# A change to a kernel

A Trainium2 kernel in Tile for eight cores. Each change is traced through the code before it is run; then its result is given, and at the end why.

## The inputs

From the reference program:

~~~python
kernel_name = 'mk_perceiver_d1_seqx_r2_924c67'
~~~

The reference program's inputs, by name, type and shape, before any split over the cores:

~~~text
x: bfloat16 [16, 128, 512]
ctx_1024: bfloat16 [16, 2048, 512]
L0_xattn_wq: bfloat16 [512, 512]
L0_xattn_bq: bfloat16 [512]
L0_xattn_wk: bfloat16 [512, 512]
L0_xattn_bk: bfloat16 [512]
L0_xattn_wv: bfloat16 [512, 512]
L0_xattn_bv: bfloat16 [512]
L0_xattn_wo: bfloat16 [512, 512]
L0_xattn_bo: bfloat16 [512]
L0_attn_ln1_scale: bfloat16 [512]
L0_attn_ln1_bias: bfloat16 [512]
L0_attn_wq: bfloat16 [512, 16, 32]
L0_attn_wk: bfloat16 [512, 16, 32]
L0_attn_wv: bfloat16 [512, 16, 32]
L0_attn_wo: bfloat16 [16, 32, 512]
L0_attn_ln2_scale: bfloat16 [512]
L0_attn_ln2_bias: bfloat16 [512]
L0_attn_w1: bfloat16 [512, 2048]
L0_attn_b1: bfloat16 [2048]
L0_attn_w2: bfloat16 [2048, 512]
L0_attn_b2: bfloat16 [512]
L0_ffn_w_gate: bfloat16 [1408, 512]
L0_ffn_w_up: bfloat16 [1408, 512]
L0_ffn_w_down: bfloat16 [512, 1408]
~~~

## The kernel

This version passes the check below. Lines that stand in the diff are not repeated here, as marked.

~~~python
import concourse.bass as bass
import concourse.tile as tile
from concourse import mybir
F32 = mybir.dt.float32
BF = mybir.dt.bfloat16
# ... lines 6 to 11 stand in the diff
S = 2048
SCALE = 1.0 / (32.0 ** 0.5)
C6 = (1.0 / 6.0) * (1.0 + 2.0 ** -22)
def input_shard_spec():
    return {
        "x": (ALLC, None, None),
        "ctx_1024": (ALLC, None, None),
        "L0_ffn_w_gate": (ALLC, None),
        "L0_ffn_w_up": (ALLC, None),
        "L0_ffn_w_down": (ALLC, None),
    }
def kernel(tc, ins, outs):
    nc = tc.nc
    out = outs[0]
    V, A, P, T, SY = nc.vector, nc.scalar, nc.gpsimd, nc.tensor, nc.sync
    from contextlib import ExitStack
    with ExitStack() as st:
        sb = st.enter_context(tc.sbuf_pool(name="sb", bufs=1))
        sb2 = st.enter_context(tc.sbuf_pool(name="sb2", bufs=2))
        sbc = st.enter_context(tc.sbuf_pool(name="sbc", bufs=8))
        ps_s = st.enter_context(tc.psum_pool(name="ps_s", bufs=1))
        ps_o = st.enter_context(tc.psum_pool(name="ps_o", bufs=2))
# ... lines 34 to 80 stand in the diff
        dsh = wsh[0:64, 2048:3456]
# ... lines 82 to 100 stand in the diff
            SY.dma_start(out=t[:], in_=ins["L0_attn_w1"][:, c * 512:(c + 1) * 512].rearrange("(k p) n -> p k n", p=128))
            w1.append(t)
        for c in range(4):
            t = sbc.tile([128, 4, 512], BF, name="ctxraw")
# ... lines 105 to 113 stand in the diff
        def ln_stats(src, tag):
            st6 = sb2.tile([128, 6], F32, name="st6")
            V.bn_stats(st6[:], src)
            mv = sb2.tile([128, 2], F32, name="mv")
            V.bn_aggr(mv[:], st6[:])
            return mv
        def rstd_of(mv, specs, tag):
            n = len(specs)
            ve = sb2.tile([128, n], F32, name="ve")
            for i, (m, a) in enumerate(specs):
                V.tensor_scalar(out=ve[:, i:i + 1], in0=mv[:, 1:2], scalar1=m, scalar2=a, op0=ALU.mult, op1=ALU.add)
# ... lines 125 to 135 stand in the diff
            am = sb2.tile([npart, nb], F32, name="q_am")
            V.tensor_reduce(out=am[:], in_=s3, axis=AX.X, op=ALU.max, apply_absolute_value=True)
            sc = sb2.tile([npart, nb], F32, name="q_sc")
            V.tensor_scalar(out=sc[:], in0=am[:], scalar1=C6, scalar2=1e-12, op0=ALU.mult, op1=ALU.max)
            inv = sb2.tile([npart, nb], F32, name="q_inv")
            V.reciprocal(inv[:], sc[:])
            bc = lambda t: t[:].unsqueeze(2).broadcast_to([npart, nb, 16])
            return s3, bc(sc), bc(inv)
        def quant(src, npart, n, dst, a, m):
            s3, sc, inv = quant_scale(src, npart, n)
            a3 = a.rearrange("p (b k) -> p b k", k=16)
            V.tensor_tensor(out=a3, in0=s3, in1=inv, op=ALU.mult)
            A.activation(out=m, in_=a, func=AF.Abs, scale=4194304.0)
            V.scalar_tensor_tensor(out=a, in0=m, scalar=6291456.0, in1=a, op0=ALU.max, op1=ALU.add)
            V.scalar_tensor_tensor(out=a, in0=m, scalar=6291456.0, in1=a, op0=ALU.max, op1=ALU.subtract)
            V.scalar_tensor_tensor(out=dst.rearrange("p (b k) -> p b k", k=16), in0=a3, scalar=-1.0,
                                   in1=sc, op0=ALU.mult, op1=ALU.mult)
        def quant_pool(src, npart, n, dst, a, m):
            s3, sc, inv = quant_scale(src, npart, n)
            a3 = a.rearrange("p (b k) -> p b k", k=16)
            P.tensor_tensor(out=a3, in0=s3, in1=inv, op=ALU.mult)
            A.activation(out=m, in_=a, func=AF.Abs, scale=4194304.0)
            P.tensor_scalar(out=m, in0=m, scalar1=6291456.0, scalar2=None, op0=ALU.max)
# ... lines 159 to 222 stand in the diff
            for bk in range(2):
                o4 = O[bk][:, 0:264].rearrange("p (s d) -> p s d", d=33)
                rl = sb2.tile([128, 8], F32, name="rl")
                V.reciprocal(rl[:], o4[:, :, 32])
                for rr in range(2):
                    V.tensor_tensor(out=d5[:, bk * 2 + rr], in0=o4[:, rr * 4:rr * 4 + 4, 0:32],
                                    in1=rl[:, rr * 4:rr * 4 + 4].unsqueeze(2).broadcast_to([128, 4, 32]), op=ALU.mult)
        wmine = sb.tile([128, 2112], BF, name="wmine")
        wall = sb.tile([128, 8, 2112], BF, name="wall")
# ... lines 232 to 293 stand in the diff
                pq = wt([128, 4, 128])
                for g in range(4):
                    for k in range(4):
                        T.matmul(pq[:, g, :], lhsT=w[:, k, g * 128:(g + 1) * 128], rhs=zT[:, k, :], start=(k == 0), stop=(k == 3))
# ... lines 298 to 320 stand in the diff
                    slot = rr * 4 + g
                    T.matmul(O[slot // 8][:, (slot % 8) * 33:(slot % 8) * 33 + 33], lhsT=am[:, rr, g, :], rhs=va[:, 4 * g + rr, :],
                             start=True, stop=True, skip_group_check=True)
            at = sbt.tile([128, 512], BF, name="ao_")
            heads_out(O, at[:])
# ... lines 326 to 350 stand in the diff
                pm = wt([128, 4, 128])
                for mi in range(4):
                    for k in range(4):
# ... lines 354 to 371 stand in the diff
            V.tensor_scalar(out=x3[:], in0=x2[:], scalar1=mv[:, 0:1], scalar2=r[:, 0:1], op0=ALU.subtract, op1=ALU.mult)
# ... lines 373 to 438 stand in the diff
~~~

## The check

Each version is built for the chip and then run in the instruction-level simulator with its race detector on. The run must end, and the outputs must be finite and agree with the reference within bounds. A version can fail by a data race, a semaphore race, a deadlock, NaN or inf, wrong values, a read of memory that it has not written, or a refusal by the build. The simulator fills memory that was never written with NaN and refuses most reads of bytes that still belong to an earlier tile. Tile gives a tile its slot at its first write; tiles of one tag take their slots in the order in which the code first writes them, while other ready work may be reordered; a deadlock over slots is found when the kernel is built. The race detector takes semaphore waits and drains, with what follows from them, as order. Queue order serves between TensorE's matmuls and transposes, except in the row-tile case below; on another engine it does not order a compute instruction's write after an earlier compute instruction's read, whatever the distance. It also counts as data races, when nothing orders them, two engines on one PSUM bank and 32-partition quadrant, reads included; two matmuls from different row tiles of one tiling mode into one bank and quadrant; and two Pool instructions in which different Q7 cores both read or both write the same 16 partitions, the cores being counted from each operand's start partition. A wait on an engine's compute instruction covers its earlier compute instructions. Most reads of SBUF or PSUM bytes last written under another tensor's name are refused, padding included.

## Change 1, to the kernel above

~~~diff
--- before.py
+++ after.py
@@ -6,6 +6,7 @@
 ALU = mybir.AluOpType
 AF = mybir.ActivationFunctionType
 AX = mybir.AxisListType
+ET = mybir.EngineType
 ALLC = ("core_a", "core_b", "hbm")
 GROUPS = [list(range(8))]
 NB = 2
@@ -34,47 +35,52 @@
         ps_w = st.enter_context(tc.psum_pool(name="ps_w", bufs=2))
         att = ExitStack()
         sb3 = att.enter_context(tc.sbuf_pool(name="sb3", bufs=2))
-        tp = [st.enter_context(tc.sbuf_pool(name="tpA", bufs=1)), None] if False else [None, None]
+        tp = [None, None]
+        ms = st.enter_context(tc.manual_schedule(engines={ET.PE, ET.Activation, ET.DVE, ET.Pool}))
         ident = sb.tile([128, 128], BF, name="ident")
-        V.memset(ident[:], 1.0)
+        P.memset(ident[:], 1.0)
         P.affine_select(out=ident[:], in_=ident[:], compare_op=ALU.is_equal, fill=0.0, base=0,
                         pattern=[[-1, 128]], channel_multiplier=1)
-        mask = sb.tile([128, 128], BF, name="mask")
-        V.memset(mask[:], 1.0)
-        P.affine_select(out=mask[:], in_=mask[:], compare_op=ALU.is_ge, fill=0.0, base=0,
+        mhalf = sb.tile([128, 2], F32, name="mhalf")
+        P.memset(mhalf[:], -0.5)
+        nmask = sb.tile([128, 128], BF, name="nmask")
+        P.memset(nmask[:], 0.0)
+        P.affine_select(out=nmask[:], in_=nmask[:], compare_op=ALU.is_ge, fill=-1e30, base=0,
                         pattern=[[1, 128]], channel_multiplier=-1)
-        mhalf = sb.tile([128, 2], F32, name="mhalf")
-        V.memset(mhalf[:], -0.5)
+        VVt = [sb3.tile([128, 4, 16, 33], BF, name=f"VV{i}") for i in range(2)]
+        for t in VVt:
+            P.memset(t[:, :, :, 32:33], 1.0)
         xs = sb.tile([128, NB, 512], BF, name="xs")
-        ctx_raw = [[], []]
-        def load_ctx(b, c, split=1):
-            src = ins["ctx_1024"][b, :, :].rearrange("(p n) h -> p n h", n=16)
+        ctx_raw = []
+        def load_ctx(n, split=1):
+            src = ins["ctx_1024"][n // 4, :, :].rearrange("(p n) h -> p n h", n=16)
             t = sbc.tile([128, 4, 512], BF, name="ctxraw")
             w = 4 // split
+            c = n % 4
             for i in range(split):
                 SY.dma_start(out=t[:, i * w:(i + 1) * w, :], in_=src[:, c * 4 + i * w:c * 4 + (i + 1) * w, :])
-            ctx_raw[b].append(t)
-        def load_w(key, kt, n, eng, rr=None):
-            t = sb.tile([128, kt, n], BF, name=dict(L0_attn_wo="w_L0_xattn_wq").get(key, "w_" + key))
+            ctx_raw.append(t)
+        def load_w(key, rr=None):
+            t = sb.tile([128, 4, 512], BF, name=dict(L0_attn_wo="w_L0_xattn_wq").get(key, "w_" + key))
             ap = ins[key]
             flat = ap.rearrange(rr) if rr else ap
-            eng.dma_start(out=t[:], in_=flat.rearrange("(k p) n -> p k n", p=128))
+            SY.dma_start(out=t[:], in_=flat.rearrange("(k p) n -> p k n", p=128))
             return t
-        load_ctx(0, 0, 2)
+        A.dma_start(out=xs[:], in_=ins["x"][:, :, :].rearrange("b p h -> p b h"))
+        load_ctx(0, 2)
         rows = sb.tile([44, 128], BF, name="rows")
         r0 = 0
         OFF = {}
-        A.dma_start(out=xs[:], in_=ins["x"][:, :, :].rearrange("b p h -> p b h"))
         for key, nr in [("L0_xattn_bq", 4), ("L0_xattn_bk", 4), ("L0_xattn_bv", 4), ("L0_attn_ln1_scale", 4),
                         ("L0_attn_ln1_bias", 4), ("L0_attn_ln2_scale", 4), ("L0_attn_ln2_bias", 4), ("L0_attn_b1", 16)]:
-            (A if r0 < 12 else P).dma_start(out=rows[r0:r0 + nr, :], in_=ins[key][:].rearrange("(g p) -> g p", p=128))
+            A.dma_start(out=rows[r0:r0 + nr, :], in_=ins[key][:].rearrange("(g p) -> g p", p=128))
             OFF[key] = r0
             r0 += nr
-        wk = load_w("L0_xattn_wk", 4, 512, SY)
-        wv = load_w("L0_xattn_wv", 4, 512, SY)
-        wq = load_w("L0_xattn_wq", 4, 512, SY)
-        for c in range(1, 4):
-            load_ctx(0, c)
+        wk = load_w("L0_xattn_wk")
+        wq = load_w("L0_xattn_wq")
+        wv = load_w("L0_xattn_wv")
+        for n in range(1, 4):
+            load_ctx(n)
         wsh = sb.tile([128, 4096], BF, name="gat")
         gsh = wsh[0:88, 0:1024].rearrange("p (j h) -> p j h", j=2)
         ush = wsh[0:88, 1024:2048].rearrange("p (j h) -> p j h", j=2)
@@ -82,19 +88,19 @@
         SY.dma_start(out=gsh, in_=ins["L0_ffn_w_gate"][:, :].rearrange("(p j) h -> p j h", j=2))
         SY.dma_start(out=ush, in_=ins["L0_ffn_w_up"][:, :].rearrange("(p j) h -> p j h", j=2))
         SY.dma_start(out=dsh, in_=ins["L0_ffn_w_down"][:, :])
-        load_ctx(1, 0)
-        wo = load_w("L0_xattn_wo", 4, 512, SY)
+        load_ctx(4)
+        load_ctx(5)
+        wo = load_w("L0_xattn_wo")
         bo_b = sb.tile([128, 512], BF, name="bo_b")
         SY.dma_start(out=bo_b[:], in_=ins["L0_xattn_bo"][:].unsqueeze(0).broadcast_to([128, 512]))
-        load_ctx(1, 1)
         b2_b = sb.tile([128, 512], BF, name="b2_b")
         SY.dma_start(out=b2_b[:], in_=ins["L0_attn_b2"][:].unsqueeze(0).broadcast_to([128, 512]))
-        aq = load_w("L0_attn_wq", 4, 512, SY, "d h m -> d (h m)")
-        ak = load_w("L0_attn_wk", 4, 512, SY, "d h m -> d (h m)")
-        av = load_w("L0_attn_wv", 4, 512, SY, "d h m -> d (h m)")
-        load_ctx(1, 2)
-        ao = load_w("L0_attn_wo", 4, 512, SY, "h m d -> (h m) d")
-        load_ctx(1, 3)
+        aq = load_w("L0_attn_wq", "d h m -> d (h m)")
+        ak = load_w("L0_attn_wk", "d h m -> d (h m)")
+        av = load_w("L0_attn_wv", "d h m -> d (h m)")
+        load_ctx(6)
+        load_ctx(7)
+        ao = load_w("L0_attn_wo", "h m d -> (h m) d")
         w1, w2 = [], []
         for c in range(4):
             t = sbc.tile([128, 4, 512], BF, name="ctxraw")
@@ -105,9 +111,6 @@
             SY.dma_start(out=t[:], in_=ins["L0_attn_w2"][c * 512:(c + 1) * 512, :].rearrange("(k p) n -> p k n", p=128))
             w2.append(t)
         cols = sb.tile([128, 44], F32, name="cols")
-        pt = ps_w.tile([128, 44], BF, name="pw")
-        T.transpose(pt[:], rows[:], ident[0:44, 0:44])
-        V.tensor_copy(cols[:], pt[:])
         def col(key, i):
             o = OFF[key] + i
             return cols[:, o:o + 1]
@@ -125,11 +128,6 @@
             r = sb2.tile([128, n], F32, name="rstd")
             P.tensor_tensor(out=r[:], in0=ve[:], in1=mhalf[:, 0:n], op=ALU.pow)
             return r
-        def transpose4(src, n=4):
-            p = ps_w.tile([128, n, 128], BF, name="pw")
-            for i in range(n):
-                T.transpose(p[:, i, :], src[:, i * 128:(i + 1) * 128], ident[:])
-            return p
         def quant_scale(src, npart, n):
             nb = n // 16
             s3 = src.rearrange("p (b k) -> p b k", k=16)
@@ -159,64 +157,85 @@
             P.tensor_tensor(out=a, in0=a, in1=m, op=ALU.add)
             P.tensor_tensor(out=a, in0=a, in1=m, op=ALU.subtract)
             P.tensor_tensor(out=dst.rearrange("p (b k) -> p b k", k=16), in0=a3, in1=sc, op=ALU.mult)
-        QT = []
-        for b in range(NB):
+        QT, xnTs, xns = [None, None], [None, None], [None, None]
+        def q_ln(b):
             mv = ln_stats(xs[:, b, :], "q")
             r = rstd_of(mv, [(1.0, 1e-5)], "q")
-            xn = sb2.tile([128, 512], BF, name="xn")
+            xn = xns[b] = sb2.tile([128, 512], BF, name="xn")
             V.tensor_scalar(out=xn[:], in0=xs[:, b, :], scalar1=mv[:, 0:1], scalar2=r[:, 0:1], op0=ALU.subtract, op1=ALU.mult)
-            p = transpose4(xn[:])
-            xnT = sb2.tile([128, 4, 128], BF, name="xnT")
-            V.tensor_copy(xnT[:], p[:])
+        def q_tr(b):
+            p = ps_w.tile([128, 4, 128], BF, name="pw")
+            for i in range(4):
+                T.transpose(p[:, i, :], xns[b][:, i * 128:(i + 1) * 128], ident[:])
+            xnTs[b] = sb2.tile([128, 4, 128], BF, name="xnT")
+            V.tensor_copy(xnTs[b][:], p[:])
+        def q_mm(b):
             pq = ps_w.tile([128, 4, 128], F32, name="pw")
             for g in range(4):
                 for k in range(4):
-                    T.matmul(pq[:, g, :], lhsT=wq[:, k, g * 128:(g + 1) * 128], rhs=xnT[:, k, :], start=(k == 0), stop=(k == 3))
-            qt = sb.tile([128, 4, 128], BF, name=f"QT{b}")
+                    T.matmul(pq[:, g, :], lhsT=wq[:, k, g * 128:(g + 1) * 128], rhs=xnTs[b][:, k, :], start=(k == 0), stop=(k == 3))
+            QT[b] = sb.tile([128, 4, 128], BF, name=f"QT{b}")
             for g in range(4):
-                V.tensor_scalar(out=qt[:, g, :], in0=pq[:, g, :], scalar1=col("L0_xattn_bq", g), scalar2=None, op0=ALU.add)
-            QT.append(qt)
-        x1s = [None, None]
-        KTs, VVs, Os = [None, None], [None, None], [None, None]
-        def proj_chunk(b, c):
-            KT = KTs[b] = sb3.tile([128, 4, 512], BF, name="KT")
-            VV = VVs[b] = sb3.tile([128, 4, 16, 33], BF, name="VV")
-            P.memset(VV[:, :, :, 32:33], 1.0)
-            ctxT = sb3.tile([128, 4, 512], BF, name="ctxT")
-            for hp in range(2):
+                V.tensor_scalar(out=QT[b][:, g, :], in0=pq[:, g, :], scalar1=col("L0_xattn_bq", g), scalar2=None, op0=ALU.add)
+        KTs, VVs, cTs, Os = {}, {}, {}, [None, None]
+        def pT(n, hp):
+            def f():
+                if hp == 0:
+                    cTs[n] = sb3.tile([128, 4, 512], BF, name="ctxT")
                 p = ps_w.tile([128, 2, 512], BF, name="pw")
                 for hh in range(2):
                     for j in range(4):
                         T.transpose(p[:, hh, j * 128:(j + 1) * 128],
-                                    ctx_raw[b][c][:, j, (hp * 2 + hh) * 128:(hp * 2 + hh + 1) * 128], ident[:])
-                V.tensor_copy(ctxT[:, hp * 2:hp * 2 + 2, :], p[:])
-            for g in range(4):
+                                    ctx_raw[n][:, j, (hp * 2 + hh) * 128:(hp * 2 + hh + 1) * 128], ident[:])
+                V.tensor_copy(cTs[n][:, hp * 2:hp * 2 + 2, :], p[:])
+            return f
+        def pK(n, g):
+            def f():
+                if g == 0:
+                    KTs[n] = sb3.tile([128, 4, 512], BF, name="KT")
                 p = ps_w.tile([128, 512], F32, name="pw")
                 for k in range(4):
-                    T.matmul(p[:], lhsT=wk[:, k, g * 128:(g + 1) * 128], rhs=ctxT[:, k, :], start=(k == 0), stop=(k == 3))
-                V.tensor_scalar(out=KT[:, g, :], in0=p[:], scalar1=col("L0_xattn_bk", g), scalar2=None, op0=ALU.add)
-            for j in range(4):
+                    T.matmul(p[:], lhsT=wk[:, k, g * 128:(g + 1) * 128], rhs=cTs[n][:, k, :], start=(k == 0), stop=(k == 3))
+                V.tensor_scalar(out=KTs[n][:, g, :], in0=p[:], scalar1=col("L0_xattn_bk", g), scalar2=None, op0=ALU.add)
+            return f
+        def pV(n, j):
+            def f():
+                VVs[n] = VVt[n % 2]
                 p = ps_w.tile([128, 512], F32, name="pw")
                 for k in range(4):
-                    T.matmul(p[:], lhsT=ctxT[:, k, j * 128:(j + 1) * 128], rhs=wv[:, k, :], start=(k == 0), stop=(k == 3))
-                A.copy(VV[:, j, :, 0:32], p[:].rearrange("p (h d) -> p h d", d=32))
-        def attn_kt(b, kt):
-            if kt == 0:
-                Os[b] = [ps_o.tile([128, 512], F32, name="Ob") for _ in range(2)]
-            O, KT, VV = Os[b], KTs[b], VVs[b]
+                    T.matmul(p[:], lhsT=cTs[n][:, k, j * 128:(j + 1) * 128], rhs=wv[:, k, :], start=(k == 0), stop=(k == 3))
+                src = p[:].rearrange("p (h d) -> p h d", d=32)
+                if j % 2 == 0:
+                    V.tensor_copy(VVs[n][:, j, :, 0:32], src)
+                else:
+                    A.copy(VVs[n][:, j, :, 0:32], src)
+            return f
+        def pieces(n):
+            t = [pT(n + 1, 0), pT(n + 1, 1)] if n < 7 else []
+            k = [pK(n, g) for g in range(4)]
+            v = [pV(n, j) for j in range(4)]
+            return k + [v[0]] + t[:1] + v[1:3] + t[1:] + v[3:]
+        def scores(n, j):
+            b = n // 4
             sps = ps_s.tile([128, 4, 512], F32, name="S")
             for g in range(4):
                 for r in range(4):
-                    T.matmul(sps[:, r, g * 128:(g + 1) * 128], lhsT=KT[32 * r:32 * r + 32, g, (kt % 4) * 128:(kt % 4) * 128 + 128],
+                    T.matmul(sps[:, r, g * 128:(g + 1) * 128], lhsT=KTs[n][32 * r:32 * r + 32, g, j * 128:j * 128 + 128],
                              rhs=QT[b][32 * r:32 * r + 32, g, :], start=True, stop=True)
             pr = sb3.tile([128, 4, 4, 128], BF, name="Pr")
             A.activation(out=pr[:].rearrange("p r g q -> p r (g q)"), in_=sps[:], func=AF.Exp, scale=SCALE)
+            return pr
+        def pv(n, j, pr):
+            b, kt = n // 4, (n % 4) * 4 + j
+            if kt == 0:
+                Os[b] = [ps_o.tile([128, 512], F32, name="Ob") for _ in range(2)]
+            O = Os[b]
             for r in range(4):
                 for g in range(4):
                     h = 4 * g + r
                     slot = r * 4 + g
                     o = O[slot // 8][:, (slot % 8) * 33:(slot % 8) * 33 + 33]
-                    T.matmul(o, lhsT=pr[:, r, g, :], rhs=VV[:, kt % 4, h, :], start=(kt == 0 and slot % 8 == 0), stop=(kt == 15),
+                    T.matmul(o, lhsT=pr[:, r, g, :], rhs=VVs[n][:, j, h, :], start=(kt == 0 and slot % 8 == 0), stop=(kt == 15),
                              skip_group_check=True)
         def heads_out(O, dst):
             d5 = dst.rearrange("p (g r d) -> p r g d", g=4, r=4)
@@ -232,62 +251,96 @@
         def ffn_weights():
             qa = sb.tile([88, 1024], F32, name="qa_w")
             qm = sb.tile([88, 1024], F32, name="qm_w")
+            jobs = [(wsh[0:88, 0:1024], 88, 1024), (wsh[0:88, 1024:2048], 88, 1024),
+                    (wsh[0:64, 2048:2752], 64, 704), (wsh[0:64, 2752:3456], 64, 704)]
+            for i, (qd, npt, n) in enumerate(jobs):
+                yield
+                s3, sc, inv = quant_scale(qd, npt, n)
+                a, m = qa[0:npt, 0:n], qm[0:npt, 0:n]
+                a3 = a.rearrange("p (b k) -> p b k", k=16)
+                P.tensor_tensor(out=a3, in0=s3, in1=inv, op=ALU.mult)
+                yield
+                yield
+                A.activation(out=m, in_=a, func=AF.Abs, scale=4194304.0)
+                P.tensor_scalar(out=m, in0=m, scalar1=6291456.0, scalar2=None, op0=ALU.max)
+                P.tensor_tensor(out=a, in0=a, in1=m, op=ALU.add)
+                P.tensor_tensor(out=a, in0=a, in1=m, op=ALU.subtract)
+                P.tensor_tensor(out=qd.rearrange("p (b k) -> p b k", k=16), in0=a3, in1=sc, op=ALU.mult)
+            yield
             for i in range(2):
                 qd = wsh[0:88, i * 1024:(i + 1) * 1024]
-                quant_pool(qd, 88, 1024, qd, qa[:], qm[:])
                 dst = wmine[:, i * 704:(i + 1) * 704].rearrange("p (k c j) -> p j k c", k=4, j=2)
                 for j in range(2):
                     p = ps_w.tile([128, 4, 88], BF, name="pw")
                     for k in range(4):
                         T.transpose(p[:, k, :], qd[:, j * 512 + k * 128:j * 512 + (k + 1) * 128], ident[0:88, 0:88])
                     V.tensor_copy(dst[:, j], p[:])
-            for i in range(2):
-                qd = wsh[0:64, 2048 + i * 704:2048 + (i + 1) * 704]
-                quant_pool(qd, 64, 704, qd, qa[0:64, 0:704], qm[0:64, 0:704])
+                    yield
+            yield
+            yield
             dst = wmine[:, 1408:2112].rearrange("p (i d) -> p i d", d=64)
             p = ps_w.tile([128, 11, 64], BF, name="pw")
             for i in range(11):
                 T.transpose(p[:, i, :], dsh[:, i * 128:(i + 1) * 128], ident[0:64, 0:64])
             V.tensor_copy(dst, p[:])
+            yield
             with tc.collective(replica_groups=GROUPS, shared_outs=[wall[:]], sems=1) as cc:
                 (recv,) = cc.sems
                 inc = cc.remote_dma_broadcast_einops(wall[:], wmine[:], remote_sem=recv, repeat="R p f -> S p R f")
                 cc.wait_inc(recv, inc, acquire=[wall[:]])
         outs_sb = sb.tile([128, NB, 512], BF, name="outs_sb")
-        gat = [None, None]
+        sbt2 = [None, None]
         def tail(b):
             sbt = tp[b]
-            wt = lambda sh, dt=F32: (ps_w.tile(sh, dt, name="pw") if b == 0 else ps_o.tile(sh, dt, name="Ob"))
+            cnt = [0]
+            def wt(sh, dt=F32):
+                cnt[0] += 1
+                if b == 1 and cnt[0] % 2:
+                    return ps_o.tile(sh, dt, name="Ob")
+                return ps_w.tile(sh, dt, name="pw")
             def tr4(src, n=4):
                 p = wt([128, n, 128], BF)
                 for i in range(n):
                     T.transpose(p[:, i, :], src[:, i * 128:(i + 1) * 128], ident[:])
                 return p
+            def affine4(dst, p, s, o):
+                for k in range(4):
+                    if k % 2 == 0:
+                        V.tensor_scalar(out=dst[:, k, :], in0=p[:, k, :], scalar1=col(s, k), scalar2=col(o, k), op0=ALU.mult, op1=ALU.add)
+                    else:
+                        A.activation(out=dst[:, k, :], in_=p[:, k, :], func=AF.Identity, scale=col(s, k), bias=col(o, k))
             ao_ = sbt.tile([128, 512], BF, name="ao_")
             heads_out(Os[b], ao_[:])
+            xb = sbt.tile([128, 512], F32, name="xb")
+            P.tensor_tensor(out=xb[:], in0=xs[:, b, :], in1=bo_b[:], op=ALU.add)
+            yield
             p = tr4(ao_[:])
             aoT = sbt.tile([128, 4, 128], BF, name="aoT")
             for k in range(4):
-                V.tensor_scalar(out=aoT[:, k, :], in0=p[:, k, :], scalar1=col("L0_xattn_bv", k), scalar2=None, op0=ALU.add)
-            xb = sbt.tile([128, 512], F32, name="xb")
-            P.tensor_tensor(out=xb[:], in0=xs[:, b, :], in1=bo_b[:], op=ALU.add)
+                if k % 2 == 0:
+                    V.tensor_scalar(out=aoT[:, k, :], in0=p[:, k, :], scalar1=col("L0_xattn_bv", k), scalar2=None, op0=ALU.add)
+                else:
+                    A.activation(out=aoT[:, k, :], in_=p[:, k, :], func=AF.Identity, bias=col("L0_xattn_bv", k))
+            yield
             pw = wt([128, 512])
             for k in range(4):
                 T.matmul(pw[:], lhsT=aoT[:, k, :], rhs=wo[:, k, :], start=(k == 0), stop=(k == 3))
             x1 = sbt.tile([128, 512], F32, name="x1")
             V.tensor_tensor(out=x1[:], in0=pw[:], in1=xb[:], op=ALU.add)
-            yield
             mv = ln_stats(x1[:], "l1")
             r = rstd_of(mv, [(1.0, 1e-5), (1.0 + 1e-6, 1e-11)], "l1")
-            y0 = sbt.tile([128, 512], F32, name="y0")
             z = sbt.tile([128, 512], BF, name="z")
             V.tensor_scalar(out=z[:], in0=x1[:], scalar1=mv[:, 0:1], scalar2=r[:, 1:2], op0=ALU.subtract, op1=ALU.mult)
-            V.tensor_scalar(out=y0[:], in0=x1[:], scalar1=mv[:, 0:1], scalar2=r[:, 0:1], op0=ALU.subtract, op1=ALU.mult)
+            y0 = sbt.tile([128, 512], F32, name="y0")
+            P.tensor_scalar(out=y0[:], in0=x1[:], scalar1=mv[:, 0:1], scalar2=r[:, 0:1], op0=ALU.subtract, op1=ALU.mult)
+            base = sbt.tile([128, 512], F32, name="xb")
+            P.tensor_tensor(out=base[:], in0=x1[:], in1=b2_b[:], op=ALU.add)
+            yield
             p = tr4(z[:])
             zT = sbt.tile([128, 4, 128], BF, name="zT")
-            for k in range(4):
-                V.tensor_scalar(out=zT[:, k, :], in0=p[:, k, :], scalar1=col("L0_attn_ln1_scale", k),
-                                scalar2=col("L0_attn_ln1_bias", k), op0=ALU.mult, op1=ALU.add)
+            affine4(zT, p, "L0_attn_ln1_scale", "L0_attn_ln1_bias")
+            va = sbt.tile([128, 16, 33], BF, name="va")
+            P.memset(va[:, :, 32:33], 1.0)
             yield
             qk = []
             for w, nm in ((aq, "fq"), (ak, "fk")):
@@ -298,23 +351,31 @@
                 f = sbt.tile([128, 4, 128], BF, name=nm)
                 V.tensor_scalar(out=f[:], in0=pq[:], scalar1=0.0, scalar2=0.001, op0=ALU.max, op1=ALU.add)
                 qk.append(f)
+                yield
             fq, fk = qk
-            pv = wt([128, 512])
+            pv_ = wt([128, 512])
             for k in range(4):
-                T.matmul(pv[:], lhsT=zT[:, k, :], rhs=av[:, k, :], start=(k == 0), stop=(k == 3))
-            va = sbt.tile([128, 16, 33], BF, name="va")
-            P.memset(va[:, :, 32:33], 1.0)
-            A.copy(va[:, :, 0:32], pv[:].rearrange("p (h d) -> p h d", d=32))
-            yield
-            sps = ps_s.tile([128, 4, 512], F32, name="S")
-            for g in range(4):
-                for rr in range(4):
-                    T.matmul(sps[:, rr, g * 128:(g + 1) * 128], lhsT=fk[32 * rr:32 * rr + 32, g, :],
-                             rhs=fq[32 * rr:32 * rr + 32, g, :], start=True, stop=True)
+                T.matmul(pv_[:], lhsT=zT[:, k, :], rhs=av[:, k, :], start=(k == 0), stop=(k == 3))
+            A.copy(va[:, :, 0:32], pv_[:].rearrange("p (h d) -> p h d", d=32))
+            yield
             am = sbt.tile([128, 4, 4, 128], BF, name="am")
+            if b == 1:
+                sps = ps_s.tile([128, 4, 512], F32, name="S")
             for rr in range(4):
-                V.tensor_tensor(out=am[:, rr], in0=sps[:, rr, :].rearrange("p (g q) -> p g q", g=4),
-                                in1=mask[:].unsqueeze(1).broadcast_to([128, 4, 128]), op=ALU.mult)
+                bank = sps[:, rr, :] if b == 1 else wt([128, 512])[:]
+                T.matmul(bank.rearrange("p (g q) -> p g q", g=4), lhsT=ident[:], rhs=nmask[:].unsqueeze(1).broadcast_to([128, 4, 128]),
+                         start=True, stop=False, skip_group_check=True)
+                for g in range(4):
+                    T.matmul(bank[:, g * 128:(g + 1) * 128], lhsT=fk[32 * rr:32 * rr + 32, g, :],
+                             rhs=fq[32 * rr:32 * rr + 32, g, :], start=False, stop=True, skip_group_check=True)
+                dst = am[:, rr].rearrange("p g q -> p (g q)")
+                if rr % 2 == 0:
+                    V.tensor_scalar(out=dst, in0=bank, scalar1=0.0, scalar2=None, op0=ALU.max)
+                else:
+                    A.activation(out=dst, in_=bank, func=AF.Relu)
+                if rr == 1:
+                    yield
+            yield
             O = [wt([128, 512]) for _ in range(2)]
             for rr in range(4):
                 for g in range(4):
@@ -326,25 +387,24 @@
             yield
             p = tr4(at[:])
             atT = sbt.tile([128, 4, 128], BF, name="aoT")
-            V.tensor_copy(atT[:], p[:])
+            V.tensor_copy(atT[:, 0:2], p[:, 0:2])
+            A.copy(atT[:, 2:4], p[:, 2:4])
+            yield
             pw = wt([128, 512])
             for k in range(4):
                 T.matmul(pw[:], lhsT=atT[:, k, :], rhs=ao[:, k, :], start=(k == 0), stop=(k == 3))
             xa = sbt.tile([128, 512], F32, name="xa")
             V.tensor_tensor(out=xa[:], in0=pw[:], in1=y0[:], op=ALU.add)
-            base = sbt.tile([128, 512], F32, name="xb")
-            P.tensor_tensor(out=base[:], in0=x1[:], in1=b2_b[:], op=ALU.add)
-            P.tensor_tensor(out=base[:], in0=base[:], in1=xa[:], op=ALU.add)
             mv = ln_stats(xa[:], "l2")
             r = rstd_of(mv, [(1.0, 1e-6)], "l2")
             y = sbt.tile([128, 512], BF, name="z")
             V.tensor_scalar(out=y[:], in0=xa[:], scalar1=mv[:, 0:1], scalar2=r[:, 0:1], op0=ALU.subtract, op1=ALU.mult)
+            P.tensor_tensor(out=base[:], in0=base[:], in1=xa[:], op=ALU.add)
             yield
             p = tr4(y[:])
             yT = sbt.tile([128, 4, 128], BF, name="zT")
-            for k in range(4):
-                V.tensor_scalar(out=yT[:, k, :], in0=p[:, k, :], scalar1=col("L0_attn_ln2_scale", k),
-                                scalar2=col("L0_attn_ln2_bias", k), op0=ALU.mult, op1=ALU.add)
+            affine4(yT, p, "L0_attn_ln2_scale", "L0_attn_ln2_bias")
+            yield
             u = sbt.tile([128, 16, 128], BF, name="u")
             o1 = OFF["L0_attn_b1"]
             for mq in range(4):
@@ -354,18 +414,17 @@
                         T.matmul(pm[:, mi, :], lhsT=w1[mq][:, k, mi * 128:(mi + 1) * 128], rhs=yT[:, k, :], start=(k == 0), stop=(k == 3))
                 V.tensor_tensor(out=u[:, mq * 4:mq * 4 + 4, :], in0=pm[:],
                                 in1=cols[:, o1 + mq * 4:o1 + mq * 4 + 4].unsqueeze(2).broadcast_to([128, 4, 128]), op=ALU.add)
+                if b == 1:
+                    A.activation(out=u[:, mq * 4:mq * 4 + 4, :], in_=u[:, mq * 4:mq * 4 + 4, :], func=AF.Gelu_apprx_tanh)
                 yield
             if b == 0:
                 A.activation(out=u[:], in_=u[:], func=AF.Gelu_apprx_tanh)
-            else:
-                for mq in range(4):
-                    A.activation(out=u[:, mq * 4:mq * 4 + 4, :], in_=u[:, mq * 4:mq * 4 + 4, :], func=AF.Gelu_apprx_tanh)
+                yield
             pw = wt([128, 512])
             for m in range(16):
                 T.matmul(pw[:], lhsT=u[:, m, :], rhs=w2[m // 4][:, m % 4, :], start=(m == 0), stop=(m == 15))
             x2 = sbt.tile([128, 512], F32, name="x1")
             V.tensor_tensor(out=x2[:], in0=pw[:], in1=base[:], op=ALU.add)
-            yield "mlp"
             mv = ln_stats(x2[:], "l3")
             r = rstd_of(mv, [(1.0, 1e-5)], "l3")
             x3 = sbt.tile([128, 512], F32, name="xb")
@@ -373,66 +432,129 @@
             xq = sbt.tile([128, 512], BF, name="z")
             qa = sbt.tile([128, 512], F32, name="xa")
             quant(x3[:], 128, 512, xq[:], qa[:], x3[:])
+            yield
             p = tr4(xq[:])
             xqT = sbt.tile([128, 4, 128], BF, name="zT")
-            V.tensor_copy(xqT[:], p[:])
+            V.tensor_copy(xqT[:, 0:2], p[:, 0:2])
+            A.copy(xqT[:, 2:4], p[:, 2:4])
             yield
             hq = sbt.tile([128, 1408], BF, name="hq")
             hqT = sbt.tile([128, 11, 128], BF, name="hqT")
-            done = 0
-            pd = ps_s.tile([128, 4, 512], F32, name="S") if b == 1 else None
-            for rp in range(4):
-                pg = wt([128, 2, 176])
-                pu = wt([128, 2, 176])
+            hs = {}
+            ptile = ps_s.tile([128, 4, 512], F32, name="S") if b == 1 else None
+            def gu_mm(rp):
+                pg = ptile[:, rp, 0:352] if b == 1 else wt([128, 352])[:]
+                pu = wt([128, 352])
                 for k in range(4):
-                    T.matmul(pg[:], lhsT=xqT[:, k, :], rhs=wall[:, 2 * rp:2 * rp + 2, k * 176:(k + 1) * 176], start=(k == 0), stop=(k == 3))
+                    T.matmul(pg.rearrange("p (a c) -> p a c", a=2), lhsT=xqT[:, k, :], rhs=wall[:, 2 * rp:2 * rp + 2, k * 176:(k + 1) * 176], start=(k == 0), stop=(k == 3))
                 for k in range(4):
-                    T.matmul(pu[:], lhsT=xqT[:, k, :], rhs=wall[:, 2 * rp:2 * rp + 2, 704 + k * 176:704 + (k + 1) * 176], start=(k == 0), stop=(k == 3))
-                th = sbt2[b].tile([128, 2, 176], F32, name="th")
-                A.activation(out=th[:], in_=pg[:], func=AF.Tanh, scale=0.5)
-                h = sbt2[b].tile([128, 2, 176], F32, name="h")
-                V.scalar_tensor_tensor(out=h[:], in0=th[:], scalar=1.0, in1=pg[:], op0=ALU.add, op1=ALU.mult)
+                    T.matmul(pu[:].rearrange("p (a c) -> p a c", a=2), lhsT=xqT[:, k, :], rhs=wall[:, 2 * rp:2 * rp + 2, 704 + k * 176:704 + (k + 1) * 176], start=(k == 0), stop=(k == 3))
+                return pg, pu
+            def gu_a(rp, pg, pu):
+                th = sbt2[b].tile([128, 352], F32, name="th")
+                A.activation(out=th[:], in_=pg, func=AF.Tanh, scale=0.5)
+                h = sbt2[b].tile([128, 352], F32, name="h")
+                V.scalar_tensor_tensor(out=h[:], in0=th[:], scalar=1.0, in1=pg, op0=ALU.add, op1=ALU.mult)
                 V.scalar_tensor_tensor(out=h[:], in0=h[:], scalar=0.5, in1=pu[:], op0=ALU.mult, op1=ALU.mult)
-                hf = h[:].rearrange("p a c -> p (a c)")
-                quant(hf, 128, 352, hq[:, rp * 352:(rp + 1) * 352], th[:].rearrange("p a c -> p (a c)"), hf)
-                new = (rp + 1) * 352 // 128
+                s3, sc, inv = quant_scale(h[:], 128, 352)
+                a = th[:]
+                P.tensor_tensor(out=a.rearrange("p (b k) -> p b k", k=16), in0=s3, in1=inv, op=ALU.mult)
+                A.activation(out=h[:], in_=a, func=AF.Abs, scale=4194304.0)
+                hs[rp] = (a, h[:], sc)
+            def gu_b(rp):
+                a, m, sc = hs[rp]
+                V.scalar_tensor_tensor(out=a, in0=m, scalar=6291456.0, in1=a, op0=ALU.max, op1=ALU.add)
+                V.scalar_tensor_tensor(out=a, in0=m, scalar=6291456.0, in1=a, op0=ALU.max, op1=ALU.subtract)
+                V.scalar_tensor_tensor(out=hq[:, rp * 352:(rp + 1) * 352].rearrange("p (b k) -> p b k", k=16),
+                                       in0=a.rearrange("p (b k) -> p b k", k=16), scalar=-1.0, in1=sc, op0=ALU.mult, op1=ALU.mult)
+            def gu_t(rp):
+                done, new = rp * 352 // 128, (rp + 1) * 352 // 128
                 p = tr4(hq[:, done * 128:new * 128], new - done)
-                V.tensor_copy(hqT[:, done:new, :], p[:])
-                done = new
-                yield
+                if b == 0:
+                    V.tensor_copy(hqT[:, done:new, :], p[:])
+                else:
+                    A.copy(hqT[:, done:new, :], p[:])
+            if b == 0:
+                for rp in range(6):
+                    if rp < 4:
+                        gu_a(rp, *gu_mm(rp))
+                    if 1 <= rp <= 4:
+                        gu_b(rp - 1)
+                    if rp >= 2:
+                        gu_t(rp - 2)
+                    yield
+            else:
+                gus = [gu_mm(rp) for rp in range(4)]
+                for rp in range(6):
+                    if rp < 4:
+                        gu_a(rp, *gus[rp])
+                    if 1 <= rp <= 4:
+                        gu_b(rp - 1)
+                    if rp >= 2:
+                        gu_t(rp - 2)
             pw = wt([128, 512])
             for i in range(11):
                 T.matmul(pw[:], lhsT=hqT[:, i, :], rhs=wall[:, :, 1408 + i * 64:1408 + (i + 1) * 64], start=(i == 0), stop=(i == 10))
             V.tensor_tensor(out=outs_sb[:, b, :], in0=pw[:], in1=x2[:], op=ALU.add)
-            gat[b] = sb.tile([128, 8, 512], BF, name="gat")
-            with tc.collective(replica_groups=GROUPS, shared_outs=[gat[b][:]], sems=1) as cc:
+            yield
+        def gather_out(b):
+            gat = sb.tile([128, 8, 512], BF, name="gat")
+            with tc.collective(replica_groups=GROUPS, shared_outs=[gat[:]], sems=1) as cc:
                 (recv,) = cc.sems
-                inc = cc.remote_dma_broadcast_einops(gat[b][:], outs_sb[:, b, :], remote_sem=recv, repeat="R p f -> S p R f")
-                cc.wait_inc(recv, inc, acquire=[gat[b][:]])
-            SY.dma_start(out=out[:, :, :].rearrange("(r b) p h -> b p r h", b=NB)[b], in_=gat[b][:])
-            yield "end"
-        sbt2 = [None, None]
+                inc = cc.remote_dma_broadcast_einops(gat[:], outs_sb[:, b, :], remote_sem=recv, repeat="R p f -> S p R f")
+                cc.wait_inc(recv, inc, acquire=[gat[:]])
+            SY.dma_start(out=out[:, :, :].rearrange("(r b) p h -> b p r h", b=NB)[b], in_=gat[:])
+        q_ln(0)
+        pt = ps_w.tile([128, 44], BF, name="pw")
+        T.transpose(pt[:], rows[:], ident[0:44, 0:44])
+        V.tensor_copy(cols[:], pt[:])
+        pT(0, 0)()
+        pT(0, 1)()
+        q_tr(0)
+        for g in range(4):
+            pK(0, g)()
+        q_mm(0)
+        q_ln(1)
+        fw = ffn_weights()
         tA = None
-        for b in range(NB):
-            for c in range(4):
-                proj_chunk(b, c)
-                for j in range(4):
-                    attn_kt(b, c * 4 + j)
-                    if tA is not None:
-                        if next(tA) == "mlp":
-                            tA_rest, tA = tA, None
-                if b == 0 and c == 1:
-                    ffn_weights()
-            if b == 0:
+        for n in range(8):
+            if n == 0:
+                todo = [[pV(0, j) for j in range(4)] + [pT(1, 0), pT(1, 1)]]
+                nx = pieces(1)
+                todo += [nx[0:3], nx[3:6], nx[6:]]
+            elif n < 7:
+                nx = pieces(n + 1)
+                todo = [nx[0:2], nx[2:4], nx[4:7], nx[7:]]
+            else:
+                todo = [[], [], [], []]
+            if n == 1:
+                todo[0].append(lambda: q_tr(1))
+                todo[1].append(lambda: q_mm(1))
+            for j in range(4):
+                pr = scores(n, j)
+                if tA is not None:
+                    next(tA, None)
+                for f in todo[j]:
+                    f()
+                if n < 4:
+                    next(fw, None)
+                pv(n, j, pr)
+                if tA is not None:
+                    next(tA, None)
+            if n == 3:
+                for _ in fw:
+                    pass
                 tp[0] = st.enter_context(tc.sbuf_pool(name="tpA", bufs=1, side="right"))
                 sbt2[0] = st.enter_context(tc.sbuf_pool(name="tpA2", bufs=1, side="right"))
                 tA = tail(0)
+                next(tA)
+        for _ in tA:
+            pass
         att.close()
         tp[1] = st.enter_context(tc.sbuf_pool(name="tpB", bufs=1, reuse_waits="tile"))
         sbt2[1] = st.enter_context(tc.sbuf_pool(name="tpB2", bufs=2, reuse_waits="tile"))
         tB = tail(1)
-        tails = [tB, tA_rest]
-        while tails:
-            for t in list(tails):
-                if next(t, "end") == "end":
-                    tails.remove(t)
+        gather_out(0)
+        for _ in tB:
+            pass
+        gather_out(1)
~~~

### Trace

1. The hunks in order.
   - Constants: `ET` is added.
   - Setup: `ms = ... tc.manual_schedule(engines={PE, Activation, DVE, Pool})`; `mask` becomes `nmask` (-1e30 above the diagonal). The VV tiles become `VVt`, tags `VV0` and `VV1` in `sb3`, with ones set once. Loads are reordered, and `ctx_raw` is one list of 8.
   - The filling of `cols` moves out to the main body, and `transpose4` is removed.
   - Projection and attention are split into `q_ln/q_tr/q_mm`, `pT/pK/pV`, `scores` and `pv`.
   - `ffn_weights` becomes a generator.
   - `tail`: `wt` alternates `Ob` and `pw` for b=1; some work moves to ACT and Pool; masking is by matmul; the final MLP is split into `gu_mm/gu_a/gu_b/gu_t`. Tiles `th` and `h` still come from `sbt2[b]`.
   - Main loop: a hand-written interleave with `next(fw)` and `next(tA)`; `gather_out` moves out. The lines creating `tpA`, `tpA2`, `tpB` and `tpB2` are unchanged context.

2. Space. Does `sb3` with two VV tags overflow, if each tag takes two slots?
   - `sb`: 7 weights of 4096 = 28672; `wall` 33792; `gat` 8192; `qa_w` and `qm_w` 8192; `wmine` 4224; `xs`, QT pair, `outs_sb` and bias rows 2048 each; small tiles about 1000. About 92256.
   - `sb2` about 6000; `sbc` 8·4096 = 32768; `sb3` 2·(4224+4224+4096+4096+4096) = 41472.
   - `tpA` about 29216; `tpA2` 2·1408 = 2816.
   - The sum is about 204528 against about 208 KiB. It fits, with more than 5 KiB to spare.

3. PSUM: `S` is 4 banks, `Ob` 2 and `pw` 2, making 8. Do two `Ob` tiles of `Os[1]` wait on `Os[0]`? `Os[1]` is first written in `pv(4,0,...)`. `heads_out(Os[0])` runs in the first `next(tA)` at the end of n=3, before it. This closes.

4. Projection slots.
   - `ctxT` for n+2 is written by `pT` inside `pieces(n+1)`, during trip n. `cTs[n]` was last read by `pV(n,3)`, in trip n-1 (n=0: in `todo[0]`, before `nx`). Two slots suffice.
   - KT(n+1) is written in trip n and needs KT(n-1), whose last reader is `scores(n-1,3)`.
   - `VVt[(n+1)%2]` is written in trip n, after trip n-1's `pv` read it.
   - n=0: `pV(0,0..3)` sits in `todo[0]`, before `pv(0,0)`. Column 32 is set by the initial Pool memset and is never overwritten.

   All close.

5. Weights. `ao` shares the slot of `wq`, so its DMA waits for `q_mm(1)` in trip 1. The eight ctx loads precede `ao`, so trips 0 to 5 are fed. `w2` needs ctx slots 4 to 7, freed by `pT(7,1)`, which is in `pieces(6)`, run at n=5. The first `w2` read is in tail(0)'s segment 19. Segment 1 is at the end of n=3; n=4 takes 2 to 9, n=5 takes 10 to 17, n=6 starts at 18. So `w2` is read in n=6, after its slots free.

6. Masking matmul. Is accumulation sound? The identity matmul with `start=True` covers all 512 columns and 128 partitions, so its bits are set everywhere. Four `start=False` matmuls, each on its own 128 columns, then add. The Trainium skill's PSUM page says a matmul without `first_mm` adds where the bit is set. -1e30 plus a small value goes to 0 under max/Relu, finite. Within one bank the 32-row matmuls all use row tile `rr`; the identity one is full-array, so it is not another row tile of the same mode. This closes.

7. Reused `tpA` tags with one slot. `base` takes `xb` after `x1` read `xb`; `x3` takes `xb` after `x2` read `base`. `y` takes `z` after `tr4(z[:])`. `qa` takes `xa` after `P.tensor_tensor(out=base..., in1=xa)`. Each successor is written after its predecessor's last reader in code order. This closes.

8. ffn generator: `sc` lives across two yields, but the next job's `quant_scale` is issued only after the current job's last Pool multiply. `for _ in fw: pass` drains it at n=3, before `tail(0)` is created. This closes.

9. tail(0)'s final MLP, `pw` slots first. Each trip: `gu_mm` takes two, `gu_a` reads both, then `gu_t` takes one. No deadlock on `pw`. `q_sc`, two slots: sc(rp) lives until `gu_b(rp)`, which follows `gu_a(rp+1)`; two are live, which fits.

10. Same question for `th` and `h`. The pool is `sbt2[0] = ...(name="tpA2", bufs=1, side="right")`: one slot per tag.
    - Trip rp=0: `gu_a(0)` writes th(0) and h(0), and stores `hs[0] = (a, h[:], sc)`, where `a = th[:]`. The guard `1 <= rp <= 4` is false, so no `gu_b`.
    - Trip rp=1: `gu_a(1, ...)` comes first. `A.activation(out=th[:], in_=pg, func=AF.Tanh...)` is the first write of th(1) and needs the slot of th(0).
    - th(0)'s last reader is the third `scalar_tensor_tensor` of `gu_b(0)`, written after `gu_a(1)` in the same trip.

    Can `gu_b(0)` run ahead? On DVE, `gu_a(1)` first issues `V.scalar_tensor_tensor(out=h[:], in0=th[:], ...)`, which needs th(1) and also the slot of h(0); h(0) is read as `m` in `gu_b(0)`.

11. Does reordering save it? Tile may move ready work, and `gu_b(0)` is ready early: its inputs are th(0), h(0) and sc(0). But `manual_schedule` names ACT and DVE, and on its reading those engines keep the written order. ACT waits at Tanh(1) for `gu_b(0)` on DVE; DVE waits at the h(1) operation for Tanh(1), ahead of `gu_b(0)`. That is a cycle, independent of timing. The body of `manual_schedule` is unseen; if it allowed reordering, the cycle could dissolve.

12. Is the pipelining needed only for b=1? `tpB2` has `bufs=2`: th(2) needs th(0), freed by `gu_b(0)` in trip 1. Four `pu` tiles take two `Ob` and two `pw`, and `gu_t(0)` follows the release of pu 0. That side closes.

13. Weighing. Accumulation, weight slots, PSUM slots and space all close. The one finding is `th`/`h` in a one-slot pool, with `gu_a(rp+1)` issued before `gu_b(rp)` on fixed-order engines. It is certain if the manual order holds, and it would be met while the kernel is built, before any value is computed. The forecast is a slot deadlock in `tail(0)`, at trip rp=1.

Verdict before the run: it deadlocks (chance of passing: 6 in 100).

### Result

The version deadlocked.

~~~text
concourse.bass_interp.DeadlockException: Deadlock detected!
Tile pw_2217 (needed by I-2218, InstMatmult from kernel.py::206) is waiting for a slot of tag 'pw' (without tag= or offset=, a tile's tag is its name) of pool 'ps_w' (bufs=2); all of that tag's slots are held by pw_2191, pw_2192.
Tile th_2201 (needed by I-2202, InstActivation from kernel.py::455) is waiting for a slot of tag 'th' (without tag= or offset=, a tile's tag is its name) of pool 'tpA2' (bufs=1); all of that tag's slots are held by th_2159.
If the tiles on a line above must be live at the same time, raise bufs= for their tag or give some of them another tag.
Core 0, ins I-2204, InstTensorScalarPtr from kernel.py::457 deadlocked waiting for instruction I-2202, InstActivation from kernel.py::455 to complete in instruction I-2204
Core 0, ins I-2205, InstTensorScalarPtr from kernel.py::458 deadlocked waiting for instruction I-2204, InstTensorScalarPtr from kernel.py::457 to complete in instruction I-2205
Core 0, ins I-2207, InstTensorReduce from kernel.py::135 deadlocked waiting for instruction I-2205, InstTensorScalarPtr from kernel.py::458 to complete in instruction I-2207
Core 0, ins I-2209, InstTensorScalarPtr from kernel.py::137 deadlocked waiting for instruction I-2207, InstTensorReduce from kernel.py::135 to complete in instruction I-2209
Core 0, ins I-2211, InstReciprocal from kernel.py::139 deadlocked waiting for instruction I-2209, InstTensorScalarPtr from kernel.py::137 to complete in instruction I-2211
Core 0, ins I-2212, InstTensorTensor from kernel.py::461 deadlocked waiting for instruction I-2211, InstReciprocal from kernel.py::139 to complete in instruction I-2212
Core 0, ins I-2212, InstTensorTensor from kernel.py::461 deadlocked waiting for instruction I-2202, InstActivation from kernel.py::455 to complete in instruction I-2212
[cut]
~~~

## Trying a fix

Steps 10 and 11 found it: Tanh(1), I-2202, needs th_2201 while th_2159 holds the one slot of tpA2. I-2204 waits for it ahead of `gu_b(0)`. The pw_2217 line is likely fallout. Two generations overlap by design, so tpA2 needs two slots, for `h` too.

~~~diff
--- before.py
+++ after.py
@@ -546,5 +546,5 @@
                     pass
                 tp[0] = st.enter_context(tc.sbuf_pool(name="tpA", bufs=1, side="right"))
-                sbt2[0] = st.enter_context(tc.sbuf_pool(name="tpA2", bufs=1, side="right"))
+                sbt2[0] = st.enter_context(tc.sbuf_pool(name="tpA2", bufs=2, side="right"))
                 tA = tail(0)
                 next(tA)
~~~

With two slots, `th` and `h` of trip 1 take fresh space, and trip 2 needs only trip 0's slots, whose last reads in `gu_b(0)` come earlier in code order. The space total rises by 2816 bytes to about 207344 of about 212,800. The S, Ob and pw lifetimes and the two q_sc slots still close. The remaining risk is a fault behind the deadlock, in the second tail, the collectives under the manual order, or the reused pools. Chance of passing: 85 in 100.

The patched version passed the check.

The run confirms that the deadlock goes once `tpA2` has two slots, and that no second fault stood behind it in the check; the patched version was not run on a chip. The patch cures the fault and keeps the interleave, at a price of 2816 bytes per partition. Another place to mend is the b == 0 loop, with `gu_b(rp - 1)` issued before `gu_a`.

## Why change 1 failed

The deciding rule: with one slot per tag, a tile's last reader must not be queued, on its own engine or through a chain of waits over others, behind work that needs the first write of its successor. Here `gu_b(0)` stands on DVE behind the h(1) operation, which needs Tanh(1). The slot count comes from the code and the message, and the fixed order from `manual_schedule`. Before the change each trip of this loop ran `quant` to its end, so every reader of `th` and `h` preceded the next trip's writes.

On a chip. The build stops while the instructions are being ordered, so no program exists and nothing reaches a chip.

The trace in hindsight. Steps 10 and 11 decided it. Step 11 rested on a reading of the unseen `manual_schedule`; the deadlock agrees with that reading.

Step 1 puts the -1e30 of `nmask` above the diagonal. In the tile as it is stored, the `affine_select` keeps 0.0 where the column is at least the partition, so the fill lies below the diagonal; this does not bear on the deadlock.

Step 2 also holds, and its space total leaves room for the second slot in the patched version. The count in step 5 holds as well: the yields of `tail` at b=0 make 14 to 17 the four `mq`, 18 the Gelu and 19 the `w2` read, and n=6 takes segments 18 to 25.

To carry over. When a loop is software-pipelined under a fixed engine order, check for each tag, with the `bufs` of each branch's own pool, that the last reader of the earlier tile is not held, directly or through other engines, behind the first write that needs its slot. Issuing the reader before that write is the simple way to ensure it; a later reader on an engine that nothing holds can still free the slot.
